# A change to a kernel

A Trainium2 kernel in Tile for eight cores. Each change is traced through the code before it is run; then its result is given, and at the end why.

## The inputs

From the reference program:

~~~python
kernel_name = 'mk_decoder_postln_d1_seqx_r2_c735e5'
~~~

The reference program's inputs, by name, type and shape, before any split over the cores:

~~~text
x: bfloat16 [16, 224, 512]
ctx_1024: bfloat16 [16, 750, 512]
L0_attn_Wq: bfloat16 [32, 32]
L0_attn_Wk: bfloat16 [32, 32]
L0_attn_Wv: bfloat16 [32, 32]
L0_attn_Wu: bfloat16 [512, 512]
L0_attn_bu: bfloat16 [512]
L0_xattn_Wq: bfloat16 [512, 512]
L0_xattn_bq: bfloat16 [512]
L0_xattn_Wk: bfloat16 [512, 512]
L0_xattn_bk: bfloat16 [512]
L0_xattn_Wv: bfloat16 [512, 512]
L0_xattn_bv: bfloat16 [512]
L0_ffn_wf: bfloat16 [512, 512]
L0_ffn_uf: bfloat16 [512, 512]
L0_ffn_bf: bfloat16 [512]
L0_ffn_wi: bfloat16 [512, 512]
L0_ffn_ui: bfloat16 [512, 512]
L0_ffn_bi: bfloat16 [512]
L0_ffn_wc: bfloat16 [512, 512]
L0_ffn_uc: bfloat16 [512, 512]
L0_ffn_bc: bfloat16 [512]
L0_ffn_wo: bfloat16 [512, 512]
L0_ffn_uo: bfloat16 [512, 512]
L0_ffn_bo: bfloat16 [512]
L0_ffn_in_c: bfloat16 [512]
~~~

## The kernel

This version passes the check below.

~~~python
from contextlib import ExitStack
import concourse.bass as bass
import concourse.tile as tile
from concourse import mybir
from concourse.kernels.custom_comms.mesh import tile_mesh_alltoall_device
F32 = mybir.dt.float32
BF = mybir.dt.bfloat16
AF = mybir.ActivationFunctionType
ALU = mybir.AluOpType
AX = mybir.AxisListType
GROUPS = [list(range(8))]
NEG = -1.0e30
D = 512
B = 224
HB = 112
T2 = 750
NB = 28
def input_shard_spec():
    return {}
def kernel(tc, ins, outs):
    nc = tc.nc
    out = outs[0]
    pid = nc.partition_id()
    pe, dve, act, pool = nc.tensor, nc.vector, nc.scalar, nc.gpsimd
    with (
        tc.sbuf_pool(name="consts", bufs=1) as cp,
        tc.sbuf_pool(name="work", bufs=2) as wp,
        tc.psum_pool(name="ps_s", bufs=2) as ps_s,
        tc.psum_pool(name="ps_m", bufs=2) as ps_m,
        tc.psum_pool(name="ps_z", bufs=1) as ps_z,
    ):
        early = ExitStack()
        ep = early.enter_context(tc.sbuf_pool(name="early", bufs=1))
        x = ins["x"]
        ctx = ins["ctx_1024"]
        dma = nc.sync
        def sb(shape, name, dt=BF, **kw):
            return cp.tile(shape, dt, name=name, **kw)
        xT = [sb([128, 4, 240], f"xT{p}") for p in range(2)]
        xn = [sb([128, 2, D], f"xn{p}") for p in range(2)]
        cT = [ep.tile([128, 4, 752], BF, name=f"cT{p}") for p in range(2)]
        cn = [ep.tile([128, 6, D], BF, name=f"cn{p}") for p in range(2)]
        def load_x(p):
            row = pid + 8 * p
            dma.dma_start_transpose(
                out=xT[p][:, :, 0:B], in_=x[bass.ds(row, 1), :, :].rearrange("o b d -> (o b) d")
            )
            dma.dma_start(
                out=xn[p][0:HB], in_=x[bass.ds(row, 1), :, :].rearrange("o (h p) d -> (o p) h d", p=HB)
            )
            for h in range(2):
                dma.dma_start(out=xn[p][HB:HB + 1, h, :], in_=ins["L0_attn_bu"][:].unsqueeze(0))
        def load_ctx_t(p):
            src = ctx[bass.ds(pid + 8 * p, 1), :, :].rearrange("o b d -> (o b) d")
            dma.dma_start_transpose(out=cT[p][:, :, 0:736], in_=src[0:736, :])
            dma.dma_start_transpose(out=cT[p][:, :, 736:752], in_=src[734:750, :])
        def load_ctx_n(p):
            src = ctx[bass.ds(pid + 8 * p, 1), :, :].rearrange("o b d -> (o b) d")
            dma.dma_start(out=cn[p][:, 0:5, :], in_=src[0:640, :].rearrange("(k p) d -> p k d", p=128))
            dma.dma_start(out=cn[p][0:110, 5, :], in_=src[640:750, :])
        slot = {"L0_attn_Wu": "sA", "L0_ffn_wo": "sA", "L0_xattn_Wq": "sB", "L0_ffn_uo": "sB"}
        def load_wT(name):
            t = sb([128, 4, D], "T_" + name, tag=slot.get(name, "T_" + name))
            dma.dma_start_transpose(out=t[:], in_=ins[name][:, :])
            return t
        def load_w(name):
            t = sb([128, 4, D], "N_" + name, tag=slot.get(name, "N_" + name))
            dma.dma_start(out=t[:], in_=ins[name][:, :].rearrange("(k p) d -> p k d", p=128))
            return t
        def load_col(name):
            t = sb([128, 4], "C_" + name)
            with nc.allow_non_contiguous_dma(reason="small bias"):
                dma.dma_start(out=t[:], in_=ins[name][:].rearrange("(k p) -> p k", p=128))
            return t
        w3 = sb([32, 3, 32], "w3")
        for i, n in enumerate(("L0_attn_Wq", "L0_attn_Wk", "L0_attn_Wv")):
            nc.scalar.dma_start(out=w3[:, i, :], in_=ins[n][:, :])
        load_x(0)
        wuT = load_wT("L0_attn_Wu")
        load_ctx_t(0)
        wq = load_w("L0_xattn_Wq")
        wk = load_w("L0_xattn_Wk")
        bq = load_col("L0_xattn_bq")
        x1s = [[sb([128, D], f"x1_{p}{i}") for i in range(2)] for p in range(2)]
        for p in range(2):
            for i in range(2):
                dma.dma_start(out=x1s[p][i][HB:HB + 1, :], in_=ins["L0_xattn_bv"][:].unsqueeze(0))
        load_ctx_n(0)
        wvT = load_wT("L0_xattn_Wv")
        load_x(1)
        gW = [load_wT("L0_ffn_w" + g) for g in "fic"]
        gb = [load_col("L0_ffn_b" + g) for g in "fic"]
        inc = load_col("L0_ffn_in_c")
        load_ctx_t(1)
        gU = [load_wT("L0_ffn_u" + g) for g in "fic"]
        load_ctx_n(1)
        woT = load_wT("L0_ffn_wo")
        uoT = load_wT("L0_ffn_uo")
        bo = sb([1, D], "bo")
        dma.dma_start(out=bo[:], in_=ins["L0_ffn_bo"][:].unsqueeze(0))
        ident = sb([128, 128], "ident")
        pool.memset(ident[:], 0.0)
        pool.affine_select(out=ident[:], in_=ident[:], pattern=[[-1, 128]], base=0, channel_multiplier=1,
                           compare_op=ALU.not_equal, fill=1.0)
        id4 = sb([32, 4, 32], "id4")
        dve.memset(id4[:], 0.0)
        dve.tensor_copy(id4[:], ident[0:32, 0:32].unsqueeze(1).to_broadcast([32, 4, 32]))
        maskS = sb([HB, 4, HB], "maskS")
        dve.memset(maskS[:], 0.0)
        pool.affine_select(out=maskS[:], in_=maskS[:], pattern=[[0, 4], [-1, HB]], base=0, channel_multiplier=1,
                           compare_op=ALU.is_ge, fill=NEG)
        oh = sb([128, 4, 128], "oh")
        dve.memset(oh[:], 0.0)
        for r in range(4):
            pool.affine_select(out=oh[32 * r:32 * r + 32], in_=oh[32 * r:32 * r + 32], pattern=[[-1, 4], [0, 128]],
                               base=0, channel_multiplier=1, compare_op=ALU.not_equal, fill=1.0)
        identb = sb([128, 128], "identb")
        pool.memset(identb[:], 0.0)
        pool.affine_select(out=identb[:], in_=identb[:], pattern=[[-1, 128]], base=0, channel_multiplier=1,
                           compare_op=ALU.not_equal, fill=1.0)
        pool.affine_select(out=identb[:, 0:HB], in_=identb[:, 0:HB], pattern=[[0, HB]], base=-HB, channel_multiplier=1,
                           compare_op=ALU.not_equal, fill=1.0)
        onesr = sb([1, 128], "onesr")
        dve.memset(onesr[:], 1.0)
        mhalf = sb([128, 2], "mhalf", F32)
        dve.memset(mhalf[:], -0.5)
        xo, qT, yT, PT0, PT1, q2T, UT, nm = [], [], [], [], [], [], [], []
        for p in range(2):
            xo.append(ep.tile([HB, 2, 16, 33], BF, name=f"xo{p}"))
            dve.memset(xo[p][:, :, :, 32:33], 1.0)
            dve.memset(xT[p][:, :, B:240], 0.0)
            qT.append(sb([128, 4, 240], f"qT{p}"))
            dve.memset(qT[p][:, :, B:240], 0.0)
            PT0.append(ep.tile([HB, 16, 240], BF, name=f"PT0{p}"))
            dve.memset(PT0[p][:, :, B:240], 0.0)
            PT1.append(sb([HB, 16, 128], f"PT1{p}"))
            dve.memset(PT1[p][:, :, HB:128], 0.0)
            nm.append(sb([HB, 2, 4, 32], f"nm{p}"))
            dve.memset(nm[p][:], 0.0)
            for lst, nme in ((yT, "yT"), (q2T, "q2T"), (UT, "UT")):
                ts = []
                for i in range(2):
                    t = sb([128, 4, 128], f"{nme}{p}{i}")
                    dve.memset(t[:, :, HB:128], 0.0)
                    ts.append(t)
                lst.append(ts)
        def misc(name, dt=F32, n=512):
            return ps_m.tile([128, n], dt, name=name, tag="misc")
        def stile(name):
            return ps_s.tile([128, 2, 512], F32, name=name, tag="S")
        wqr = sb([32, 4, 32], "wqr")
        dve.tensor_copy(wqr[:], w3[:, 0, :].unsqueeze(1).to_broadcast([32, 4, 32]))
        aq = sb([128, 128], "aq")
        wv4 = sb([128, 128], "wv4")
        dve.memset(aq[:], 0.0)
        dve.memset(wv4[:], 0.0)
        pt = misc("pa")
        pe.matmul(pt[:, 0:32], lhsT=wqr[:].rearrange("p r c -> p (r c)"), rhs=w3[:, 1, :], start=True, stop=True)
        for r in range(4):
            q = slice(32 * r, 32 * r + 32)
            (dve.tensor_scalar if r % 2 else lambda o, i, s, _, __: act.activation(o, i, AF.Copy, scale=s))(
                aq[q, q], pt[q, 0:32], float(D) ** -0.5, None, ALU.mult)
        pt = misc("pv")
        pe.matmul(pt[:, 0:32], lhsT=id4[:].rearrange("p r c -> p (r c)"), rhs=w3[:, 2, :], start=True, stop=True)
        for r in range(4):
            q = slice(32 * r, 32 * r + 32)
            dve.tensor_copy(wv4[q, q], pt[q, 0:32])
        wvu = sb([128, 4, D], "wvu")
        def fold_self():
            for g in range(4):
                pt = misc("pvu")
                pe.matmul(pt[:], lhsT=wv4[:], rhs=wuT[:, g, :], start=True, stop=True)
                act.copy(wvu[:, g, :], pt[:])
        wa = sb([128, 4, D], "wa")
        bqk = sb([128, 4], "bqk", F32)
        def fold_xattn():
            for dc in range(4):
                pt = misc("pwa")
                for k in range(4):
                    pe.matmul(pt[:], lhsT=wq[:, k, dc * 128:dc * 128 + 128], rhs=wk[:, k, :], start=(k == 0), stop=(k == 3))
                act.copy(wa[:, dc, :], pt[:])
            pt = misc("pbq")
            for dc in range(4):
                for k in range(4):
                    pe.matmul(pt[:, dc:dc + 1], lhsT=wk[:, k, dc * 128:dc * 128 + 128], rhs=bq[:, k:k + 1],
                              start=(k == 0), stop=(k == 3))
            dve.tensor_copy(bqk[:], pt[:, 0:4])
        gbs = sb([128, 3, 4], "gbs", F32)
        GS = (2.0, 2.0, 4.0)
        def prep_gates():
            for q in range(3):
                pool.tensor_scalar(gbs[:, q, :], gb[q][:], GS[q], None, ALU.mult)
            pool.tensor_scalar(gU[2][:], gU[2][:], 2.0, None, ALU.mult)
        def layernorm(dst, src, tag):
            st = wp.tile([HB, 6], F32, name="st_" + tag)
            mv = wp.tile([HB, 2], F32, name="mv_" + tag)
            rs = wp.tile([HB, 1], F32, name="rs_" + tag)
            dve.bn_stats(st[:], src)
            dve.bn_aggr(mv[:], st[:])
            pool.tensor_scalar(rs[:], mv[:, 1:2], 1e-5, None, ALU.add)
            pool.tensor_tensor(rs[:], rs[:], mhalf[0:HB, 0:1], ALU.pow)
            dve.tensor_scalar(dst, src, mv[:, 0:1], rs[:], ALU.subtract, ALU.mult)
        snd = [sb([128, 8, 4, NB], f"snd{p}") for p in range(2)]
        rcv = [sb([128, 8, 4, NB], f"rcv{p}") for p in range(2)]
        def self_attention(p):
            pool.tensor_copy(xo[p][:, :, :, 0:32], xn[p][0:HB].rearrange("p i (h c) -> p i h c", c=32))
            for gg in range(2):
                pt = misc("pq")
                for g2 in range(2):
                    pe.matmul(pt[:, g2 * B:(g2 + 1) * B], lhsT=aq[:], rhs=xT[p][:, gg * 2 + g2, 0:B], start=True, stop=True)
                act.copy(qT[p][:, gg * 2:gg * 2 + 2, 0:B], pt[:, 0:2 * B].rearrange("p (g b) -> p g b", g=2))
            nmp = wp.tile([HB, 2, 4, 4], F32, name="nmp")
            nmT = wp.tile([128, 2, HB], BF, name="nmT")
            def row_max(ib):
                for jb in range(ib + 1):
                    for u in range(2):
                        S = stile("S")
                        diag = ib == jb
                        if diag:
                            for r2 in range(2):
                                pe.matmul(S[:, r2, 0:448], lhsT=ident[0:HB, :], rhs=maskS[:].rearrange("p g j -> p (g j)"),
                                          start=True, stop=False, skip_group_check=True)
                        for g in range(4):
                            for r2 in range(2):
                                q = slice(32 * (2 * u + r2), 32 * (2 * u + r2) + 32)
                                pe.matmul(S[:, r2, g * HB:(g + 1) * HB],
                                          lhsT=qT[p][q, g, ib * HB:ib * HB + 128],
                                          rhs=xT[p][q, g, jb * HB:(jb + 1) * HB],
                                          start=(not diag and g == 0), stop=True, skip_group_check=True)
                        sv = S[0:HB, :, 0:448].rearrange("p r (g j) -> p r g j", g=4)
                        dst = nm[p][:, 0, 2 * u:2 * u + 2, 0:4] if ib == 0 else nmp[:, jb, 2 * u:2 * u + 2, :]
                        dve.tensor_reduce(dst, sv, axis=AX.X, op=ALU.max, negate=True)
                if ib:
                    dve.tensor_tensor(nm[p][:, 1, :, 0:4], nmp[:, 0], nmp[:, 1], ALU.min)
                ptb = misc("pnm", BF, 1024)
                pe.transpose(ptb[:, 0:HB], nm[p][:, ib].rearrange("p r g -> p (r g)"), ident[0:HB, 0:HB])
                dve.tensor_copy(nmT[:, ib, :], ptb[:, 0:HB])
            def exps(ib):
                for jb in range(ib + 1):
                    for u in range(2):
                        S = stile("S2")
                        for g in range(4):
                            for r2 in range(2):
                                q = slice(32 * (2 * u + r2), 32 * (2 * u + r2) + 32)
                                pe.matmul(S[:, r2, g * HB:(g + 1) * HB],
                                          lhsT=xT[p][q, g, jb * HB:jb * HB + 128],
                                          rhs=qT[p][q, g, ib * HB:(ib + 1) * HB],
                                          start=(g == 0), stop=False, skip_group_check=True)
                            for r2 in range(2):
                                q = slice(32 * (2 * u + r2), 32 * (2 * u + r2) + 32)
                                pe.matmul(S[:, r2, g * HB:(g + 1) * HB], lhsT=oh[q, g, :], rhs=nmT[q, ib, :],
                                          start=False, stop=True, skip_group_check=True)
                        sv = S[0:HB, :, 0:448].rearrange("p r (g j) -> p r g j", g=4)
                        if jb == 0:
                            dst = PT0[p][:, 8 * u:8 * u + 8, ib * HB:(ib + 1) * HB]
                        else:
                            dst = PT1[p][:, 8 * u:8 * u + 8, 0:HB]
                        act.activation(dst.rearrange("p (r g) i -> p r g i", r=2), sv, AF.Exp)
                        if ib == jb:
                            pool.affine_select(out=dst, in_=dst, pattern=[[0, 8], [1, HB]], base=0, channel_multiplier=-1,
                                               compare_op=ALU.is_ge, fill=0.0)
            def values(ib):
                Y = stile("Y")
                for r in range(4):
                    for g in range(4):
                        h, q = 4 * g + r, 4 * r + g
                        o = Y[:, h // 8, (h % 8) * 33:(h % 8) * 33 + 33]
                        first = r == 0 and g in (0, 2)
                        pe.matmul(o, lhsT=PT0[p][:, q, ib * HB:ib * HB + 128], rhs=xo[p][:, 0, h, :],
                                  start=first, stop=(ib == 0), skip_group_check=True)
                        if ib:
                            pe.matmul(o, lhsT=PT1[p][:, q, :], rhs=xo[p][:, 1, h, :],
                                      start=False, stop=True, skip_group_check=True)
                yv = Y[0:HB, :, 0:264].rearrange("p t (h c) -> p t h c", c=33)
                rec = wp.tile([HB, 2, 8], F32, name="rec")
                dve.reciprocal(rec[:], yv[:, :, :, 32])
                yn = wp.tile([HB, 2, 8, 32], BF, name="yn")
                dve.tensor_tensor(yn[:], yv[:, :, :, 0:32], rec[:].unsqueeze(3).to_broadcast([HB, 2, 8, 32]), ALU.mult)
                ptb = misc("pyt", BF, 1024)
                ynf = yn[:].rearrange("p t h c -> p (t h c)")
                for g in range(4):
                    pe.transpose(ptb[:, g * HB:(g + 1) * HB], ynf[:, g * 128:(g + 1) * 128], ident[0:HB, 0:HB])
                act.copy(yT[p][ib][:, :, 0:HB], ptb[:, 0:4 * HB].rearrange("p (g b) -> p g b", g=4))
            row_max(0)
            row_max(1)
            exps(0)
            exps(1)
            for ib in range(2):
                values(ib)
        def out_proj(p, ib):
            pt = misc("po")
            pe.matmul(pt[:], lhsT=identb[0:HB + 1, :], rhs=xn[p][0:HB + 1, ib, :], start=True, stop=False)
            for g in range(4):
                pe.matmul(pt[:], lhsT=yT[p][ib][:, g, :], rhs=wvu[:, g, :], start=False, stop=(g == 3))
            layernorm(x1s[p][ib][0:HB, :], pt[0:HB, :], "a")
        def cross_attention(p, ib):
            x1 = x1s[p][ib]
            x1T = wp.tile([128, 4, HB], BF, name="x1T")
            ptb = misc("pxt", BF, 1024)
            for k in range(4):
                pe.transpose(ptb[:, k * HB:(k + 1) * HB], x1[0:HB, k * 128:(k + 1) * 128], ident[0:HB, 0:HB])
            act.copy(x1T[:], ptb[:, 0:4 * HB].rearrange("p (k b) -> p k b", k=4))
            pt = misc("pq2")
            for dc in range(4):
                for k in range(4):
                    pe.matmul(pt[:, dc * HB:(dc + 1) * HB], lhsT=wa[:, k, dc * 128:(dc + 1) * 128], rhs=x1T[:, k, :],
                              start=(k == 0), stop=(k == 3))
            qt = q2T[p][ib]
            dve.tensor_tensor(qt[:, :, 0:HB], pt[:, 0:4 * HB].rearrange("p (k b) -> p k b", k=4),
                              bqk[:].unsqueeze(2).to_broadcast([128, 4, HB]), ALU.add)
            S = stile("Sx")
            for k in range(4):
                pe.matmul(S[:, 0, :], lhsT=qt[:, k, :], rhs=cT[p][:, k, 0:512], start=(k == 0), stop=(k == 3), skip_group_check=True)
                pe.matmul(S[:, 1, 0:224], lhsT=qt[:, k, :], rhs=cT[p][:, k, 512:736], start=(k == 0), stop=(k == 3), skip_group_check=True)
                pe.matmul(S[:, 1, 224:238], lhsT=qt[:, k, :], rhs=cT[p][:, k, 738:752], start=False, stop=(k == 3), skip_group_check=True)
            sv = S[0:HB].rearrange("p t j -> p (t j)")[:, 0:T2]
            nmx = wp.tile([HB, 1], F32, name="nmx")
            dve.tensor_reduce(nmx[:], sv, axis=AX.X, op=ALU.max, negate=True)
            P = wp.tile([HB, 768], BF, name="P")
            sm = wp.tile([HB, 1], F32, name="sm")
            act.activation(P[:, 0:T2], sv, AF.Exp, bias=nmx[:], accum_out=sm[:])
            rr = wp.tile([HB, 1], F32, name="rr")
            dve.reciprocal(rr[:], sm[:])
            dg = wp.tile([HB, HB], BF, name="dg")
            dve.tensor_scalar(dg[:], ident[0:HB, 0:HB], rr[:], None, ALU.mult)
            R = stile("R")
            for c in range(6):
                w = 128 if c < 5 else 110
                pe.matmul(R[0:w, c // 3, (c % 3) * HB:(c % 3 + 1) * HB], lhsT=P[:, c * 128:c * 128 + w], rhs=dg[:],
                          start=True, stop=True)
            PT2 = wp.tile([128, 6, HB], BF, name="PT2")
            dve.tensor_copy(PT2[:, 0:3, :], R[:, 0, 0:3 * HB].rearrange("p (k b) -> p k b", k=3))
            act.copy(PT2[:, 3:5, :], R[:, 1, 0:2 * HB].rearrange("p (k b) -> p k b", k=2))
            dve.tensor_copy(PT2[0:110, 5, :], R[0:110, 1, 2 * HB:3 * HB])
            pt = misc("pu")
            for dc in range(4):
                for c in range(6):
                    w = 128 if c < 5 else 110
                    pe.matmul(pt[:, dc * HB:(dc + 1) * HB], lhsT=cn[p][0:w, c, dc * 128:(dc + 1) * 128], rhs=PT2[0:w, c, :],
                              start=(c == 0), stop=(c == 5))
            act.copy(UT[p][ib][:, :, 0:HB], pt[:, 0:4 * HB].rearrange("p (g b) -> p g b", g=4))
            pt = misc("pxo")
            pe.matmul(pt[:], lhsT=identb[0:HB + 1, :], rhs=x1[0:HB + 1, :], start=True, stop=False)
            for k in range(4):
                pe.matmul(pt[:], lhsT=UT[p][ib][:, k, :], rhs=wvT[:, k, :], start=False, stop=(k == 3))
            x2 = wp.tile([HB, D], BF, name="x2")
            layernorm(x2[:], pt[0:HB, :], "b")
            ptb = misc("px2", BF, 1024)
            for k in range(4):
                pe.transpose(ptb[:, k * HB:(k + 1) * HB], x2[:, k * 128:(k + 1) * 128], ident[0:HB, 0:HB])
            act.copy(snd[p][:, 4 * ib:4 * ib + 4].rearrange("p s k b -> p k s b"),
                     ptb[:, 0:4 * HB].rearrange("p (k s b) -> p k s b", k=4, s=4))
        def exchange(p):
            tile_mesh_alltoall_device(
                tc,
                rcv[p][:].rearrange("p r k b -> p r (k b)"),
                snd[p][:].rearrange("p r k b -> p r (k b)"),
                replica_groups=GROUPS,
            )
        XP = [sb([128, 2, 6, 8, NB], f"XP{p}") for p in range(2)]
        def gate_inputs(p):
            for hf in range(2):
                for q in range(3):
                    pt = misc("pg")
                    for o2 in range(2):
                        oc = 2 * hf + o2
                        for k in range(4):
                            pe.matmul(pt[:, o2 * B:(o2 + 1) * B], lhsT=gW[q][:, k, oc * 128:(oc + 1) * 128], rhs=rcv[p][:, :, k, :],
                                      start=(k == 0), stop=(k == 3))
                    if q == 1:
                        for o2 in range(2):
                            act.activation(XP[p][:, hf, q * 2 + o2].rearrange("p t b -> p (t b)"), pt[:, o2 * B:(o2 + 1) * B],
                                           AF.Identity, bias=gbs[:, q, 2 * hf + o2:2 * hf + o2 + 1], scale=GS[q])
                    else:
                        dve.scalar_tensor_tensor(
                            XP[p][:, hf, q * 2:q * 2 + 2].rearrange("p o t b -> p o (t b)"),
                            pt[:, 0:2 * B].rearrange("p (o n) -> p o n", o=2), GS[q],
                            gbs[:, q, 2 * hf:2 * hf + 2].unsqueeze(2).to_broadcast([128, 2, B]), ALU.mult, ALU.add)
        state = {}
        def scan_init():
            for hf in range(2):
                s = wp.tile([128, 2, NB], F32, name=f"s{hf}")
                sbf = wp.tile([128, 2, NB], BF, name=f"sb{hf}")
                src = inc[:, 2 * hf:2 * hf + 2].unsqueeze(2).to_broadcast([128, 2, NB])
                dve.tensor_scalar(s[:], src, 2.0, None, ALU.mult)
                dve.tensor_scalar(sbf[:], src, 2.0, None, ALU.mult)
                state[hf] = (s, sbf)
        def scan(p):
            for t in range(8):
                Z = [ps_z.tile([128, 6, NB], F32, name=f"Z{hf}") for hf in range(2)]
                for hf in range(2):
                    pe.matmul(Z[hf][:], lhsT=ident[:], rhs=XP[p][:, hf, :, t, :], start=True, stop=False, skip_group_check=True)
                def mm(hf, ks):
                    for q in range(3):
                        for o2 in range(2):
                            oc = 2 * hf + o2
                            for k in ks:
                                pe.matmul(Z[hf][:, q * 2 + o2, :], lhsT=gU[q][:, k, oc * 128:(oc + 1) * 128],
                                          rhs=state[k // 2][1][:, k % 2, :], start=False, stop=(k == 3), skip_group_check=True)
                mm(0, (0, 1))
                mm(1, (0, 1))
                mm(0, (2, 3))
                mm(1, (2, 3))
                for hf in range(2):
                    s = state[hf][0]
                    G = wp.tile([128, 3, 2, NB], F32, name=f"G{hf}")
                    act.activation(G[:], Z[hf][:].rearrange("p (q o) b -> p q o b", q=3), AF.Tanh, scale=0.25)
                    bb = wp.tile([128, 2, NB], F32, name=f"bb{hf}")
                    aa = wp.tile([128, 2, NB], F32, name=f"aa{hf}")
                    dve.scalar_tensor_tensor(bb[:], G[:, 1], 1.0, G[:, 2], ALU.add, ALU.mult)
                    dve.scalar_tensor_tensor(aa[:], G[:, 0], 1.0, s[:], ALU.add, ALU.mult)
                    sn = wp.tile([128, 2, NB], F32, name=f"s{hf}")
                    sbf = wp.tile([128, 2, NB], BF, name=f"sb{hf}")
                    dve.scalar_tensor_tensor(sbf[:], aa[:], 0.5, bb[:], ALU.mult, ALU.add)
                    dve.scalar_tensor_tensor(sn[:], aa[:], 0.5, bb[:], ALU.mult, ALU.add)
                    state[hf] = (sn, sbf)
        rp = [sb([128, 4, 8, NB], f"rp{p}") for p in range(2)]
        def repack(p):
            pool.tensor_copy(rp[p][:], rcv[p][:].rearrange("p t k b -> p k t b"))
        self_attention(0)
        fold_self()
        fold_xattn()
        prep_gates()
        for ib in range(2):
            out_proj(0, ib)
        for ib in range(2):
            cross_attention(0, ib)
        exchange(0)
        gate_inputs(0)
        scan_init()
        scan(0)
        repack(0)
        self_attention(1)
        for ib in range(2):
            out_proj(1, ib)
        for ib in range(2):
            cross_attention(1, ib)
        exchange(1)
        gate_inputs(1)
        repack(1)
        scan(1)
        early.close()
        with tc.sbuf_pool(name="outp", bufs=1) as op:
            every = op.tile([HB, 4, 8, D], BF, name="every")
            H = [stile("H") for _ in range(2)]
            def rows(rt, k):
                return rp[rt // 2][:, k, (rt % 2) * 4:(rt % 2) * 4 + 4, :].rearrange("p t b -> p (t b)")
            for rt in range(4):
                hv = H[rt // 2][0:HB, rt % 2, :]
                pe.matmul(hv, lhsT=onesr[:, 0:HB], rhs=bo[:], start=True, stop=False, skip_group_check=True)
                for k in range(4):
                    pe.matmul(hv, lhsT=rows(rt, k), rhs=woT[:, k, :], start=False, stop=False, skip_group_check=True)
            c4 = sb([128, 4, 4, NB], "c4")
            for hf in range(2):
                dve.tensor_scalar(c4[:, 2 * hf:2 * hf + 2], state[hf][0][:].unsqueeze(2).to_broadcast([128, 2, 4, NB]), 0.5,
                                  None, ALU.mult)
            with tc.collective(replica_groups=GROUPS, shared_outs=[every[:]], sems=4) as cc:
                for rt in range(4):
                    hv = H[rt // 2][0:HB, rt % 2, :]
                    for k in range(4):
                        pe.matmul(hv, lhsT=c4[:, k].rearrange("p t b -> p (t b)"), rhs=uoT[:, k, :],
                                  start=False, stop=(k == 3), skip_group_check=True)
                    hh = wp.tile([HB, D], BF, name="hh")
                    act.activation(hh[:], hv, AF.Tanh)
                    yp = misc("yp")
                    for k in range(4):
                        pe.matmul(yp[0:HB, k * 128:(k + 1) * 128], lhsT=rows(rt, k), rhs=ident[:],
                                  start=(k == 0), stop=False, skip_group_check=True)
                    pe.matmul(yp[0:HB, :], lhsT=ident[0:HB, 0:HB], rhs=hh[:], start=False, stop=True, skip_group_check=True)
                    fin = wp.tile([HB, D], BF, name=f"fin{rt}")
                    layernorm(fin[:], yp[0:HB, :], "c")
                    cc.remote_dma_broadcast_einops(every[:, rt], fin[:], remote_sem=cc.sems[rt], repeat="R p f -> S p R f")
                for rt in range(4):
                    cc.wait_inc(cc.sems[rt], 16, acquire=[every[:, rt]])
            for rt in range(4):
                for t4 in range(4):
                    dma.dma_start(
                        out=out[rt * 4 + t4, :, :].rearrange("(r b) d -> b r d", b=NB),
                        in_=every[t4 * NB:(t4 + 1) * NB, rt],
                    )
~~~

## The check

Each version is built for the chip and then run in the instruction-level simulator with its race detector on. The run must end, and the outputs must be finite and agree with the reference within bounds. A version can fail by a data race, a semaphore race, a deadlock, NaN or inf, wrong values, a read of memory that it has not written, or a refusal by the build. The simulator fills memory that was never written with NaN and refuses most reads of bytes that still belong to an earlier tile. Tile gives a tile its slot at its first write; tiles of one tag take their slots in the order in which the code first writes them, while other ready work may be reordered; a deadlock over slots is found when the kernel is built. The race detector takes semaphore waits and drains, with what follows from them, as order. Queue order serves between TensorE's matmuls and transposes, except in the row-tile case below; on another engine it does not order a compute instruction's write after an earlier compute instruction's read, whatever the distance. It also counts as data races, when nothing orders them, two engines on one PSUM bank and 32-partition quadrant, reads included; two matmuls from different row tiles of one tiling mode into one bank and quadrant; and two Pool instructions in which different Q7 cores both read or both write the same 16 partitions, the cores being counted from each operand's start partition. A wait on an engine's compute instruction covers its earlier compute instructions. Most reads of SBUF or PSUM bytes last written under another tensor's name are refused, padding included.

## Change 1, to the kernel above

~~~diff
--- before.py
+++ after.py
@@ -73,26 +73,26 @@
                 dma.dma_start(out=t[:], in_=ins[name][:].rearrange("(k p) -> p k", p=128))
             return t
         w3 = sb([32, 3, 32], "w3")
+        load_x(0)
         for i, n in enumerate(("L0_attn_Wq", "L0_attn_Wk", "L0_attn_Wv")):
             nc.scalar.dma_start(out=w3[:, i, :], in_=ins[n][:, :])
-        load_x(0)
         wuT = load_wT("L0_attn_Wu")
-        load_ctx_t(0)
         wq = load_w("L0_xattn_Wq")
         wk = load_w("L0_xattn_Wk")
         bq = load_col("L0_xattn_bq")
+        load_x(1)
+        load_ctx_t(0)
         x1s = [[sb([128, D], f"x1_{p}{i}") for i in range(2)] for p in range(2)]
         for p in range(2):
             for i in range(2):
                 dma.dma_start(out=x1s[p][i][HB:HB + 1, :], in_=ins["L0_xattn_bv"][:].unsqueeze(0))
         load_ctx_n(0)
         wvT = load_wT("L0_xattn_Wv")
-        load_x(1)
         gW = [load_wT("L0_ffn_w" + g) for g in "fic"]
         gb = [load_col("L0_ffn_b" + g) for g in "fic"]
         inc = load_col("L0_ffn_in_c")
+        gU = [load_wT("L0_ffn_u" + g) for g in "fic"]
         load_ctx_t(1)
-        gU = [load_wT("L0_ffn_u" + g) for g in "fic"]
         load_ctx_n(1)
         woT = load_wT("L0_ffn_wo")
         uoT = load_wT("L0_ffn_uo")
@@ -131,8 +131,8 @@
             dve.memset(xT[p][:, :, B:240], 0.0)
             qT.append(sb([128, 4, 240], f"qT{p}"))
             dve.memset(qT[p][:, :, B:240], 0.0)
-            PT0.append(ep.tile([HB, 16, 240], BF, name=f"PT0{p}"))
-            dve.memset(PT0[p][:, :, B:240], 0.0)
+            PT0.append(ep.tile([HB, 2, 16, 128], BF, name=f"PT0{p}"))
+            dve.memset(PT0[p][:, :, :, HB:128], 0.0)
             PT1.append(sb([HB, 16, 128], f"PT1{p}"))
             dve.memset(PT1[p][:, :, HB:128], 0.0)
             nm.append(sb([HB, 2, 4, 32], f"nm{p}"))
@@ -144,7 +144,11 @@
                     dve.memset(t[:, :, HB:128], 0.0)
                     ts.append(t)
                 lst.append(ts)
-        def misc(name, dt=F32, n=512):
+        zi = [0]
+        def misc(name, dt=F32, n=512, z=False):
+            if z:
+                zi[0] ^= 1
+                return ps_z.tile([128, n], dt, name=name, tag=f"Z{zi[0]}")
             return ps_m.tile([128, n], dt, name=name, tag="misc")
         def stile(name):
             return ps_s.tile([128, 2, 512], F32, name=name, tag="S")
@@ -168,18 +172,20 @@
         wvu = sb([128, 4, D], "wvu")
         def fold_self():
             for g in range(4):
-                pt = misc("pvu")
+                pt = misc("pvu", z=True)
                 pe.matmul(pt[:], lhsT=wv4[:], rhs=wuT[:, g, :], start=True, stop=True)
                 act.copy(wvu[:, g, :], pt[:])
+                yield
         wa = sb([128, 4, D], "wa")
         bqk = sb([128, 4], "bqk", F32)
         def fold_xattn():
             for dc in range(4):
-                pt = misc("pwa")
+                pt = misc("pwa", z=True)
                 for k in range(4):
                     pe.matmul(pt[:], lhsT=wq[:, k, dc * 128:dc * 128 + 128], rhs=wk[:, k, :], start=(k == 0), stop=(k == 3))
                 act.copy(wa[:, dc, :], pt[:])
-            pt = misc("pbq")
+                yield
+            pt = misc("pbq", z=True)
             for dc in range(4):
                 for k in range(4):
                     pe.matmul(pt[:, dc:dc + 1], lhsT=wk[:, k, dc * 128:dc * 128 + 128], rhs=bq[:, k:k + 1],
@@ -190,75 +196,73 @@
         def prep_gates():
             for q in range(3):
                 pool.tensor_scalar(gbs[:, q, :], gb[q][:], GS[q], None, ALU.mult)
-            pool.tensor_scalar(gU[2][:], gU[2][:], 2.0, None, ALU.mult)
+            dve.tensor_scalar(gU[2][:], gU[2][:], 2.0, None, ALU.mult)
         def layernorm(dst, src, tag):
             st = wp.tile([HB, 6], F32, name="st_" + tag)
             mv = wp.tile([HB, 2], F32, name="mv_" + tag)
             rs = wp.tile([HB, 1], F32, name="rs_" + tag)
             dve.bn_stats(st[:], src)
             dve.bn_aggr(mv[:], st[:])
-            pool.tensor_scalar(rs[:], mv[:, 1:2], 1e-5, None, ALU.add)
+            dve.tensor_scalar(rs[:], mv[:, 1:2], 1e-5, None, ALU.add)
             pool.tensor_tensor(rs[:], rs[:], mhalf[0:HB, 0:1], ALU.pow)
             dve.tensor_scalar(dst, src, mv[:, 0:1], rs[:], ALU.subtract, ALU.mult)
         snd = [sb([128, 8, 4, NB], f"snd{p}") for p in range(2)]
         rcv = [sb([128, 8, 4, NB], f"rcv{p}") for p in range(2)]
-        def self_attention(p):
+        def self_attention(p, z):
             pool.tensor_copy(xo[p][:, :, :, 0:32], xn[p][0:HB].rearrange("p i (h c) -> p i h c", c=32))
             for gg in range(2):
-                pt = misc("pq")
+                pt = misc("pq", z=z)
                 for g2 in range(2):
                     pe.matmul(pt[:, g2 * B:(g2 + 1) * B], lhsT=aq[:], rhs=xT[p][:, gg * 2 + g2, 0:B], start=True, stop=True)
                 act.copy(qT[p][:, gg * 2:gg * 2 + 2, 0:B], pt[:, 0:2 * B].rearrange("p (g b) -> p g b", g=2))
+                yield
             nmp = wp.tile([HB, 2, 4, 4], F32, name="nmp")
             nmT = wp.tile([128, 2, HB], BF, name="nmT")
-            def row_max(ib):
-                for jb in range(ib + 1):
-                    for u in range(2):
-                        S = stile("S")
-                        diag = ib == jb
-                        if diag:
-                            for r2 in range(2):
-                                pe.matmul(S[:, r2, 0:448], lhsT=ident[0:HB, :], rhs=maskS[:].rearrange("p g j -> p (g j)"),
-                                          start=True, stop=False, skip_group_check=True)
-                        for g in range(4):
-                            for r2 in range(2):
-                                q = slice(32 * (2 * u + r2), 32 * (2 * u + r2) + 32)
-                                pe.matmul(S[:, r2, g * HB:(g + 1) * HB],
-                                          lhsT=qT[p][q, g, ib * HB:ib * HB + 128],
-                                          rhs=xT[p][q, g, jb * HB:(jb + 1) * HB],
-                                          start=(not diag and g == 0), stop=True, skip_group_check=True)
-                        sv = S[0:HB, :, 0:448].rearrange("p r (g j) -> p r g j", g=4)
-                        dst = nm[p][:, 0, 2 * u:2 * u + 2, 0:4] if ib == 0 else nmp[:, jb, 2 * u:2 * u + 2, :]
-                        dve.tensor_reduce(dst, sv, axis=AX.X, op=ALU.max, negate=True)
+            def row_max(ib, jb, u):
+                S = stile("S")
+                diag = ib == jb
+                if diag:
+                    for r2 in range(2):
+                        pe.matmul(S[:, r2, 0:448], lhsT=ident[0:HB, :], rhs=maskS[:].rearrange("p g j -> p (g j)"),
+                                  start=True, stop=False, skip_group_check=True)
+                for g in range(4):
+                    for r2 in range(2):
+                        q = slice(32 * (2 * u + r2), 32 * (2 * u + r2) + 32)
+                        pe.matmul(S[:, r2, g * HB:(g + 1) * HB],
+                                  lhsT=qT[p][q, g, ib * HB:ib * HB + 128],
+                                  rhs=xT[p][q, g, jb * HB:(jb + 1) * HB],
+                                  start=(not diag and g == 0), stop=True, skip_group_check=True)
+                sv = S[0:HB, :, 0:448].rearrange("p r (g j) -> p r g j", g=4)
+                dst = nm[p][:, 0, 2 * u:2 * u + 2, 0:4] if ib == 0 else nmp[:, jb, 2 * u:2 * u + 2, :]
+                dve.tensor_reduce(dst, sv, axis=AX.X, op=ALU.max, negate=True)
+            def max_T(ib):
                 if ib:
                     dve.tensor_tensor(nm[p][:, 1, :, 0:4], nmp[:, 0], nmp[:, 1], ALU.min)
-                ptb = misc("pnm", BF, 1024)
+                ptb = misc("pnm", BF, 1024, z=z)
                 pe.transpose(ptb[:, 0:HB], nm[p][:, ib].rearrange("p r g -> p (r g)"), ident[0:HB, 0:HB])
                 dve.tensor_copy(nmT[:, ib, :], ptb[:, 0:HB])
-            def exps(ib):
-                for jb in range(ib + 1):
-                    for u in range(2):
-                        S = stile("S2")
-                        for g in range(4):
-                            for r2 in range(2):
-                                q = slice(32 * (2 * u + r2), 32 * (2 * u + r2) + 32)
-                                pe.matmul(S[:, r2, g * HB:(g + 1) * HB],
-                                          lhsT=xT[p][q, g, jb * HB:jb * HB + 128],
-                                          rhs=qT[p][q, g, ib * HB:(ib + 1) * HB],
-                                          start=(g == 0), stop=False, skip_group_check=True)
-                            for r2 in range(2):
-                                q = slice(32 * (2 * u + r2), 32 * (2 * u + r2) + 32)
-                                pe.matmul(S[:, r2, g * HB:(g + 1) * HB], lhsT=oh[q, g, :], rhs=nmT[q, ib, :],
-                                          start=False, stop=True, skip_group_check=True)
-                        sv = S[0:HB, :, 0:448].rearrange("p r (g j) -> p r g j", g=4)
-                        if jb == 0:
-                            dst = PT0[p][:, 8 * u:8 * u + 8, ib * HB:(ib + 1) * HB]
-                        else:
-                            dst = PT1[p][:, 8 * u:8 * u + 8, 0:HB]
-                        act.activation(dst.rearrange("p (r g) i -> p r g i", r=2), sv, AF.Exp)
-                        if ib == jb:
-                            pool.affine_select(out=dst, in_=dst, pattern=[[0, 8], [1, HB]], base=0, channel_multiplier=-1,
-                                               compare_op=ALU.is_ge, fill=0.0)
+            def exps(ib, jb, u):
+                S = stile("S2")
+                for g in range(4):
+                    for r2 in range(2):
+                        q = slice(32 * (2 * u + r2), 32 * (2 * u + r2) + 32)
+                        pe.matmul(S[:, r2, g * HB:(g + 1) * HB],
+                                  lhsT=xT[p][q, g, jb * HB:jb * HB + 128],
+                                  rhs=qT[p][q, g, ib * HB:(ib + 1) * HB],
+                                  start=(g == 0), stop=False, skip_group_check=True)
+                    for r2 in range(2):
+                        q = slice(32 * (2 * u + r2), 32 * (2 * u + r2) + 32)
+                        pe.matmul(S[:, r2, g * HB:(g + 1) * HB], lhsT=oh[q, g, :], rhs=nmT[q, ib, :],
+                                  start=False, stop=True, skip_group_check=True)
+                sv = S[0:HB, :, 0:448].rearrange("p r (g j) -> p r g j", g=4)
+                if jb == 0:
+                    dst = PT0[p][:, ib, 8 * u:8 * u + 8, 0:HB]
+                else:
+                    dst = PT1[p][:, 8 * u:8 * u + 8, 0:HB]
+                act.activation(dst.rearrange("p (r g) i -> p r g i", r=2), sv, AF.Exp)
+                if ib == jb:
+                    pool.affine_select(out=dst, in_=dst, pattern=[[0, 8], [1, HB]], base=0, channel_multiplier=-1,
+                                       compare_op=ALU.is_ge, fill=0.0)
             def values(ib):
                 Y = stile("Y")
                 for r in range(4):
@@ -266,7 +270,7 @@
                         h, q = 4 * g + r, 4 * r + g
                         o = Y[:, h // 8, (h % 8) * 33:(h % 8) * 33 + 33]
                         first = r == 0 and g in (0, 2)
-                        pe.matmul(o, lhsT=PT0[p][:, q, ib * HB:ib * HB + 128], rhs=xo[p][:, 0, h, :],
+                        pe.matmul(o, lhsT=PT0[p][:, ib, q, :], rhs=xo[p][:, 0, h, :],
                                   start=first, stop=(ib == 0), skip_group_check=True)
                         if ib:
                             pe.matmul(o, lhsT=PT1[p][:, q, :], rhs=xo[p][:, 1, h, :],
@@ -276,19 +280,39 @@
                 dve.reciprocal(rec[:], yv[:, :, :, 32])
                 yn = wp.tile([HB, 2, 8, 32], BF, name="yn")
                 dve.tensor_tensor(yn[:], yv[:, :, :, 0:32], rec[:].unsqueeze(3).to_broadcast([HB, 2, 8, 32]), ALU.mult)
-                ptb = misc("pyt", BF, 1024)
+                ptb = misc("pyt", BF, 1024, z=z)
                 ynf = yn[:].rearrange("p t h c -> p (t h c)")
                 for g in range(4):
                     pe.transpose(ptb[:, g * HB:(g + 1) * HB], ynf[:, g * 128:(g + 1) * 128], ident[0:HB, 0:HB])
                 act.copy(yT[p][ib][:, :, 0:HB], ptb[:, 0:4 * HB].rearrange("p (g b) -> p g b", g=4))
-            row_max(0)
-            row_max(1)
-            exps(0)
-            exps(1)
-            for ib in range(2):
-                values(ib)
-        def out_proj(p, ib):
-            pt = misc("po")
+            row_max(0, 0, 0)
+            yield
+            row_max(0, 0, 1)
+            yield
+            row_max(1, 1, 0)
+            max_T(0)
+            yield
+            row_max(1, 1, 1)
+            yield
+            exps(0, 0, 0)
+            yield
+            row_max(1, 0, 0)
+            yield
+            exps(0, 0, 1)
+            yield
+            row_max(1, 0, 1)
+            yield
+            max_T(1)
+            values(0)
+            yield
+            for jb in (1, 0):
+                for u in range(2):
+                    exps(1, jb, u)
+                    yield
+            values(1)
+            yield
+        def out_proj(p, ib, z):
+            pt = misc("po", z=z)
             pe.matmul(pt[:], lhsT=identb[0:HB + 1, :], rhs=xn[p][0:HB + 1, ib, :], start=True, stop=False)
             for g in range(4):
                 pe.matmul(pt[:], lhsT=yT[p][ib][:, g, :], rhs=wvu[:, g, :], start=False, stop=(g == 3))
@@ -300,6 +324,7 @@
             for k in range(4):
                 pe.transpose(ptb[:, k * HB:(k + 1) * HB], x1[0:HB, k * 128:(k + 1) * 128], ident[0:HB, 0:HB])
             act.copy(x1T[:], ptb[:, 0:4 * HB].rearrange("p (k b) -> p k b", k=4))
+            yield
             pt = misc("pq2")
             for dc in range(4):
                 for k in range(4):
@@ -308,6 +333,7 @@
             qt = q2T[p][ib]
             dve.tensor_tensor(qt[:, :, 0:HB], pt[:, 0:4 * HB].rearrange("p (k b) -> p k b", k=4),
                               bqk[:].unsqueeze(2).to_broadcast([128, 4, HB]), ALU.add)
+            yield
             S = stile("Sx")
             for k in range(4):
                 pe.matmul(S[:, 0, :], lhsT=qt[:, k, :], rhs=cT[p][:, k, 0:512], start=(k == 0), stop=(k == 3), skip_group_check=True)
@@ -321,17 +347,17 @@
             act.activation(P[:, 0:T2], sv, AF.Exp, bias=nmx[:], accum_out=sm[:])
             rr = wp.tile([HB, 1], F32, name="rr")
             dve.reciprocal(rr[:], sm[:])
-            dg = wp.tile([HB, HB], BF, name="dg")
-            dve.tensor_scalar(dg[:], ident[0:HB, 0:HB], rr[:], None, ALU.mult)
-            R = stile("R")
+            dve.tensor_scalar(P[:, 0:T2], P[:, 0:T2], rr[:], None, ALU.mult)
+            yield
+            ptb = misc("pR", BF, 1024)
             for c in range(6):
                 w = 128 if c < 5 else 110
-                pe.matmul(R[0:w, c // 3, (c % 3) * HB:(c % 3 + 1) * HB], lhsT=P[:, c * 128:c * 128 + w], rhs=dg[:],
-                          start=True, stop=True)
+                pe.transpose(ptb[0:w, c * HB:(c + 1) * HB], P[:, c * 128:c * 128 + w], ident[0:HB, 0:HB])
             PT2 = wp.tile([128, 6, HB], BF, name="PT2")
-            dve.tensor_copy(PT2[:, 0:3, :], R[:, 0, 0:3 * HB].rearrange("p (k b) -> p k b", k=3))
-            act.copy(PT2[:, 3:5, :], R[:, 1, 0:2 * HB].rearrange("p (k b) -> p k b", k=2))
-            dve.tensor_copy(PT2[0:110, 5, :], R[0:110, 1, 2 * HB:3 * HB])
+            dve.tensor_copy(PT2[:, 0:3, :], ptb[:, 0:3 * HB].rearrange("p (k b) -> p k b", k=3))
+            act.copy(PT2[:, 3:5, :], ptb[:, 3 * HB:5 * HB].rearrange("p (k b) -> p k b", k=2))
+            dve.tensor_copy(PT2[0:110, 5, :], ptb[0:110, 5 * HB:6 * HB])
+            yield
             pt = misc("pu")
             for dc in range(4):
                 for c in range(6):
@@ -339,17 +365,20 @@
                     pe.matmul(pt[:, dc * HB:(dc + 1) * HB], lhsT=cn[p][0:w, c, dc * 128:(dc + 1) * 128], rhs=PT2[0:w, c, :],
                               start=(c == 0), stop=(c == 5))
             act.copy(UT[p][ib][:, :, 0:HB], pt[:, 0:4 * HB].rearrange("p (g b) -> p g b", g=4))
+            yield
             pt = misc("pxo")
             pe.matmul(pt[:], lhsT=identb[0:HB + 1, :], rhs=x1[0:HB + 1, :], start=True, stop=False)
             for k in range(4):
                 pe.matmul(pt[:], lhsT=UT[p][ib][:, k, :], rhs=wvT[:, k, :], start=False, stop=(k == 3))
             x2 = wp.tile([HB, D], BF, name="x2")
             layernorm(x2[:], pt[0:HB, :], "b")
+            yield
             ptb = misc("px2", BF, 1024)
             for k in range(4):
                 pe.transpose(ptb[:, k * HB:(k + 1) * HB], x2[:, k * 128:(k + 1) * 128], ident[0:HB, 0:HB])
             act.copy(snd[p][:, 4 * ib:4 * ib + 4].rearrange("p s k b -> p k s b"),
                      ptb[:, 0:4 * HB].rearrange("p (k s b) -> p k s b", k=4, s=4))
+            yield
         def exchange(p):
             tile_mesh_alltoall_device(
                 tc,
@@ -358,24 +387,27 @@
                 replica_groups=GROUPS,
             )
         XP = [sb([128, 2, 6, 8, NB], f"XP{p}") for p in range(2)]
-        def gate_inputs(p):
+        def gate_inputs(p, th):
+            n = 4 * NB
+            ts = slice(4 * th, 4 * th + 4)
             for hf in range(2):
                 for q in range(3):
                     pt = misc("pg")
                     for o2 in range(2):
                         oc = 2 * hf + o2
                         for k in range(4):
-                            pe.matmul(pt[:, o2 * B:(o2 + 1) * B], lhsT=gW[q][:, k, oc * 128:(oc + 1) * 128], rhs=rcv[p][:, :, k, :],
-                                      start=(k == 0), stop=(k == 3))
+                            pe.matmul(pt[:, o2 * n:(o2 + 1) * n], lhsT=gW[q][:, k, oc * 128:(oc + 1) * 128],
+                                      rhs=rcv[p][:, ts, k, :], start=(k == 0), stop=(k == 3))
                     if q == 1:
                         for o2 in range(2):
-                            act.activation(XP[p][:, hf, q * 2 + o2].rearrange("p t b -> p (t b)"), pt[:, o2 * B:(o2 + 1) * B],
+                            act.activation(XP[p][:, hf, q * 2 + o2, ts, :].rearrange("p t b -> p (t b)"), pt[:, o2 * n:(o2 + 1) * n],
                                            AF.Identity, bias=gbs[:, q, 2 * hf + o2:2 * hf + o2 + 1], scale=GS[q])
                     else:
                         dve.scalar_tensor_tensor(
-                            XP[p][:, hf, q * 2:q * 2 + 2].rearrange("p o t b -> p o (t b)"),
-                            pt[:, 0:2 * B].rearrange("p (o n) -> p o n", o=2), GS[q],
-                            gbs[:, q, 2 * hf:2 * hf + 2].unsqueeze(2).to_broadcast([128, 2, B]), ALU.mult, ALU.add)
+                            XP[p][:, hf, q * 2:q * 2 + 2, ts, :].rearrange("p o t b -> p o (t b)"),
+                            pt[:, 0:2 * n].rearrange("p (o n) -> p o n", o=2), GS[q],
+                            gbs[:, q, 2 * hf:2 * hf + 2].unsqueeze(2).to_broadcast([128, 2, n]), ALU.mult, ALU.add)
+                    yield
         state = {}
         def scan_init():
             for hf in range(2):
@@ -387,9 +419,9 @@
                 state[hf] = (s, sbf)
         def scan(p):
             for t in range(8):
-                Z = [ps_z.tile([128, 6, NB], F32, name=f"Z{hf}") for hf in range(2)]
+                Z = [ps_z.tile([128, 512], F32, name=f"Zs{hf}", tag=f"Z{hf}")[:, 0:6 * NB].rearrange("p (q b) -> p q b", b=NB) for hf in range(2)]
                 for hf in range(2):
-                    pe.matmul(Z[hf][:], lhsT=ident[:], rhs=XP[p][:, hf, :, t, :], start=True, stop=False, skip_group_check=True)
+                    pe.matmul(Z[hf], lhsT=ident[:], rhs=XP[p][:, hf, :, t, :], start=True, stop=False, skip_group_check=True)
                 def mm(hf, ks):
                     for q in range(3):
                         for o2 in range(2):
@@ -404,7 +436,7 @@
                 for hf in range(2):
                     s = state[hf][0]
                     G = wp.tile([128, 3, 2, NB], F32, name=f"G{hf}")
-                    act.activation(G[:], Z[hf][:].rearrange("p (q o) b -> p q o b", q=3), AF.Tanh, scale=0.25)
+                    act.activation(G[:], Z[hf].rearrange("p (q o) b -> p q o b", q=3), AF.Tanh, scale=0.25)
                     bb = wp.tile([128, 2, NB], F32, name=f"bb{hf}")
                     aa = wp.tile([128, 2, NB], F32, name=f"aa{hf}")
                     dve.scalar_tensor_tensor(bb[:], G[:, 1], 1.0, G[:, 2], ALU.add, ALU.mult)
@@ -414,31 +446,54 @@
                     dve.scalar_tensor_tensor(sbf[:], aa[:], 0.5, bb[:], ALU.mult, ALU.add)
                     dve.scalar_tensor_tensor(sn[:], aa[:], 0.5, bb[:], ALU.mult, ALU.add)
                     state[hf] = (sn, sbf)
+                yield
         rp = [sb([128, 4, 8, NB], f"rp{p}") for p in range(2)]
         def repack(p):
             pool.tensor_copy(rp[p][:], rcv[p][:].rearrange("p t k b -> p k t b"))
-        self_attention(0)
-        fold_self()
-        fold_xattn()
+        def seq(*gens):
+            for g in gens:
+                yield from g
+        def call(f, *a):
+            f(*a)
+            yield
+        def run(*pairs):
+            live = [[g, n] for g, n in pairs]
+            while live:
+                for e in list(live):
+                    for _ in range(e[1]):
+                        if next(e[0], live) is live:
+                            live.remove(e)
+                            break
+        run((self_attention(0, False), 1), (seq(fold_self(), fold_xattn()), 1))
+        run(
+            (seq(call(out_proj, 0, 0, False), cross_attention(0, 0)), 1),
+            (seq(call(out_proj, 0, 1, False), cross_attention(0, 1)), 1),
+            (seq(self_attention(1, True), call(out_proj, 1, 0, True), call(out_proj, 1, 1, True)), 2),
+        )
+        exchange(0)
         prep_gates()
-        for ib in range(2):
-            out_proj(0, ib)
-        for ib in range(2):
-            cross_attention(0, ib)
-        exchange(0)
-        gate_inputs(0)
         scan_init()
-        scan(0)
+        for _ in gate_inputs(0, 0):
+            pass
+        def later_gates():
+            yield from gate_inputs(0, 1)
+        def second():
+            a, b = cross_attention(1, 0), cross_attention(1, 1)
+            for _ in a:
+                yield
+                if next(b, a) is a:
+                    break
+                yield
+            yield from b
+            exchange(1)
+            yield
+            yield from gate_inputs(1, 0)
+            yield from gate_inputs(1, 1)
+        run((scan(0), 1), (later_gates(), 2), (second(), 2))
         repack(0)
-        self_attention(1)
-        for ib in range(2):
-            out_proj(1, ib)
-        for ib in range(2):
-            cross_attention(1, ib)
-        exchange(1)
-        gate_inputs(1)
         repack(1)
-        scan(1)
+        for _ in scan(1):
+            pass
         early.close()
         with tc.sbuf_pool(name="outp", bufs=1) as op:
             every = op.tile([HB, 4, 8, D], BF, name="every")
~~~

### Trace

1. Hunks in order.
- Loads: `load_x(0)` ahead of the `w3` loads; `load_x(1)` and `gU` earlier; `load_ctx_t` later. Same tiles.
- `PT0`: [HB,16,240] becomes [HB,2,16,128]; pad memset on HB:128.
- `misc(..., z=True)` takes tags `Z1`, `Z0` alternately in `ps_z`.
- `fold_self`, `fold_xattn`, `self_attention`, `cross_attention`, `gate_inputs`, `scan` become generators.
- `prep_gates` and `layernorm` each move one op from Pool to Vector.
- `self_attention`: steps split by (ib, jb, u) and reordered.
- `cross_attention`: `dg` and `R` go; `P` is scaled in place and transposed into a bf16 `misc` tile.
- `gate_inputs` halved over t by `th`; `Z` is a [128,512] tile viewed as [128,6,28].
- Driver: `run` interleaves generators; `prep_gates`, `exchange` and `repack` move.

2. Loads. Could a moved DMA sit behind a slot it needs freed itself? `woT` shares `sA` with `wuT`, whose reads are in `fold_self`; `uoT` shares `sB` with `wq`, read in `fold_xattn`. `fold_self` needs `wuT` and `wv4` (from `w3` on the scalar queue and `id4`). `fold_xattn` needs `wq`, `wk`, `bq`. All are issued ahead of `woT`, and only `bo` and the output stores follow `uoT` among the printed sync DMAs. No cycle. All printed transposing DMAs stay on `nc.sync`.

3. `PT0`. 2*16*128 = 4096 bf16, 8192 B against 7680, so 1 KiB more in all. The printed tiles total roughly 114 KB consts, 45 KB early and about 20 KB work, far under the 208 KiB per partition that the Trainium skill gives under SBUF size. `exps(0,0,u)` writes `PT0[p][:, 0, 8u:8u+8, 0:HB]`; `exps(1,0,u)` writes index 1. `values` reads `PT0[p][:, ib, q, :]`, 128 columns: 0:112 from Exp, 112:128 from the memset. Every byte has a writer under this name.

4. Order in `self_attention`. Trip by trip: row_max(0,0,0), (0,0,1), (1,1,0), then `max_T(0)`, which reads `nm[:,0]`, complete for u=0,1 with the rest zeroed by memset. Then (1,1,1), exps(0,0,0), (1,0,0), exps(0,0,1), (1,0,1). `max_T(1)` reads `nmp[:,0]` and `nmp[:,1]`: four writers, all earlier. `values(0)` follows both exps of ib=0. exps (1,1,u) then (1,0,u) fill `PT1` and `PT0[:,1]` before `values(1)`. The index q in `values` is 4r+g, and Exp stores (r2,g) at 8u+4r2+g with r=2u+r2: the same number. Values match.

5. Row tiles in `S`. Does the new order put two row tiles of one mode into one bank? In a tile, bank r2 receives only row tile 32*(2u+r2) among the 32-row matmuls; the mask matmul has 112 rows, another mode. The next user of the slot waits for the reader (`tensor_reduce` or Exp), which itself waited on those matmuls. Closed by `S[:, r2, ...]` with `q` depending on r2.

6. PSUM space and slots. `ps_s` 2x2 banks, `ps_m` 2, `ps_z` tags Z0 and Z1 one each: 8 banks. [128,1024] bf16 and [128,512] fp32 are both 2 KiB. First run: fold uses Z, `self_attention(0, False)` uses misc. Second run: `self_attention(1, True)` and `out_proj(1,...)` use Z, cross attention uses misc. `scan` begins only after `run` drained the list, so no long-held Z meets a `misc(z=True)`. Every PSUM tile is written and fully read before the `yield` that follows, so each slot wait points to earlier code; no deadlock over S, misc or Z.

7. Work tiles held across yields. `cross_attention` holds `x1T` and `P`, `rr`, `PT2`, `x2`, with bufs=2. At most two such generators are live: (0,0),(0,1) in the second run, (1,0),(1,1) in `second`. A third `P` waits on a tile whose last reader stands earlier. `nmp` and `nmT` are made once per p. No cycle here either.

8. `P` and the transposes. Exp writes `P[:, 0:750]` and `sm`; Vector rescales the same range exactly in place, not a shifted overlap. Six transposes read c*128..+w, the last 640..750, all written. Output: bf16 `ptb[0:w, c*112:...]`, 672 elements = 1344 B, in one bank. The Trainium skill, under PSUM, says a 2-byte transpose writes word pairs, right for unit step and even runs on 4-byte boundaries: 112 is even and c*224 B is a multiple of 4. Its clearing of bits harms nothing, as nothing accumulates. Reads: 0:560 on 128 partitions (c<5) and 0:110 for c=5. Input, identity and output are bf16.

9. Does `ptb` collide? Vector reads columns 0:336 and 560:672, Scalar reads 336:560: one bank, two engines, and reads count. They are accesses to one tile, and Tile serializes any same-bank pair of two engines within a tensor. The suspicion closes there.

10. `layernorm`: `rs` is written by Vector, then raised by Pool, then read by Vector; Tile places those waits. All operands of the add and the pow on `rs` are SBUF, [112,1] fp32. `gU[2]` is scaled once, in `prep_gates`, before `scan`; `gbs` before `gate_inputs(0, 0)`. Both legal.

11. `gate_inputs`: n=112, output 224 fp32 columns, inside a bank; the second o2 group's start comes after the first group has ended. th=0 fills t 0..3, six segments, all run before `scan(0)`. th=1 runs two segments a round: rounds 1, 2, 3 emit all six after t=0, 1, 2; t=4 is traced in round 5. XP is written before it is read.

12. `run` and `second`. `next(e[0], live) is live` ends a generator once. In `second`, a has seven yields; after each, b advances one; then a ends and `yield from b` finishes b before `exchange(1)`. `snd[1]` is complete. `fold_xattn` ends without a yield after `bqk`, but its code runs before exhaustion. `out_proj(1,...)` and `wvu` precede cross attention of p=1. `repack(0)` reads `rcv[0]`, which only `exchange(0)` writes.

13. The exchange helper's body is left out; its two calls keep order and operands, on separate tiles. `Z[hf]` as a view reads columns 0:168, all written by the identity matmul with start=True.

14. Weighing: no fault was followed to an end. The riskiest new access is the bf16 `ptb` of `pR`, read by two engines in one bank, closed by Tile's ordering of same-bank pairs within a tensor; next is XP at t=4, closed by the round count of step 11. The forecast is a pass, with residual doubt over the unseen exchange helper.

Verdict before the run: it passes the check (chance of passing: 83 in 100).

### Result

The version passed the check.

## Why change 1 passed

A near version read memory that it had not written, or went out of bounds:

~~~text
concourse.bass_interp.WorkerFailure: Worker process crashed during simulation: 1 (exit code 1), 2 (exit code 1), 3 (exit code 1), 4 (exit code 1), 5 (exit code 1), 6 (exit code 1), 7 (exit code 1), 8 (exit code 1)
Worker 1 raised RuntimeError: Attempt to read data for sbuf tensor PT00_235 (id: 46) accessed memory that's partially uninitialized
(The other workers' errors are in this exception's `raised`, and on stderr.)
~~~

From that version to this one:

~~~diff
--- before.py
+++ after.py
@@ -132,6 +132,6 @@
             qT.append(sb([128, 4, 240], f"qT{p}"))
             dve.memset(qT[p][:, :, B:240], 0.0)
-            PT0.append(ep.tile([HB, 16, 240], BF, name=f"PT0{p}"))
-            dve.memset(PT0[p][:, :, B:240], 0.0)
+            PT0.append(ep.tile([HB, 2, 16, 128], BF, name=f"PT0{p}"))
+            dve.memset(PT0[p][:, :, :, HB:128], 0.0)
             PT1.append(sb([HB, 16, 128], f"PT1{p}"))
             dve.memset(PT1[p][:, :, HB:128], 0.0)
@@ -257,5 +257,5 @@
                 sv = S[0:HB, :, 0:448].rearrange("p r (g j) -> p r g j", g=4)
                 if jb == 0:
-                    dst = PT0[p][:, 8 * u:8 * u + 8, ib * HB:(ib + 1) * HB]
+                    dst = PT0[p][:, ib, 8 * u:8 * u + 8, 0:HB]
                 else:
                     dst = PT1[p][:, 8 * u:8 * u + 8, 0:HB]
@@ -271,5 +271,5 @@
                         o = Y[:, h // 8, (h % 8) * 33:(h % 8) * 33 + 33]
                         first = r == 0 and g in (0, 2)
-                        pe.matmul(o, lhsT=PT0[p][:, q, ib * HB:ib * HB + 128], rhs=xo[p][:, 0, h, :],
+                        pe.matmul(o, lhsT=PT0[p][:, ib, q, :], rhs=xo[p][:, 0, h, :],
                                   start=first, stop=(ib == 0), skip_group_check=True)
                         if ib:
~~~

The near version broke at `PT0`, because the new order runs `values(0)` before any `exps(1, jb, u)`. In the old layout `values` took `PT0[p][:, q, ib * HB:ib * HB + 128]`; for ib=0 that is columns 0 to 127. `exps(0, ...)` wrote only columns 0 to 111 and the memset only 224 to 239, so columns 112 to 127 had to come from the ib=1 Exp. In the kernel before the change `exps(0)` and `exps(1)` both stand before `values(ib)`, which protected that read.

The near version kept the old layout under the new order, and its message names `PT00_235` as "partially uninitialized"; the message does not name the reading instruction, but of the printed reads of `PT0` only the `values(0)` matmuls take columns that nothing has yet written.

In this version `PT0` is `[HB, 2, 16, 128]`. `exps` writes `PT0[p][:, ib, 8 * u:8 * u + 8, 0:HB]` and `dve.memset(PT0[p][:, :, :, HB:128], 0.0)` fills the last 16 columns, so `PT0[p][:, ib, q, :]` reads 128 columns all written before `values(0)`, whatever ib=1 does. The deciding rule, that most reads of unwritten bytes are refused, comes from the stated check and the message.

On a chip. No chip run of this version is shown, and a pass in the simulator leaves that open.

The trace in hindsight. The forecast was right. Step 3 decided it: Exp fills columns 0:112 and the memset 112:128 of each ib half. Step 14 ranked `ptb` of `pR` as riskiest, and did not note that the old layout fails under the new order.

Step 6 holds: `scan` writes both Z tiles and reads them in the same trip, and the last `misc` of `fold_xattn`, `pbq`, has no yield after it but is read before the generator ends.

Step 3's "about 20 KB work" is too low: with two buffers for each name, and `hh` and the four `fin` tiles counted, the printed work tiles come to about 29 KB. The total is then about 188 KB, which still fits. Step 7 lists `rr` among the tiles held across yields, but `rr` is written and last read before one `yield`; its conclusion is not affected.

Step 13 rested on the left-out exchange helper. The result settles that doubt, in the simulator.

To carry over. When calls are reordered so that a reader moves ahead of some writers of a buffer, list every column its padded window reads and check that each has a writer earlier in the new order.
